# Neighbour max-pooling in layer 2: how the accumulator's clearing, the edge-limit signal and the pooling counts are synchronised

A Trainium2 kernel in raw Bass, reviewed for correctness before it was run.

## The reference

~~~python
import numpy as np
import jax
import jax.numpy as jnp
def _softmax(x, axis=-1):
    return jax.nn.softmax(x, axis=axis)
def _gelu(x):
    return jax.nn.gelu(x, approximate=True)
def _silu(x):
    return jax.nn.silu(x)
def _sigmoid(x):
    return jax.nn.sigmoid(x)
def _layernorm(x, axis=-1, eps=1e-05):
    m = jnp.mean(x, axis=axis, keepdims=True)
    v = jnp.var(x, axis=axis, keepdims=True)
    return (x - m) / jnp.sqrt(v + eps)
def _scatter_add(tgt, idx, src, axis=0):
    return tgt.at[idx].add(src)
def _segment_sum(src, seg, n):
    return jax.ops.segment_sum(src, seg, n)
kernel_name = 'mk_adj_preln_d4_adj_r2_c7b0a1'
def setup_inputs(seed: int=0):
    np.random.seed(seed)
    _w = jnp.asarray
    def _rec_inputs():
        import jax
        import jax.numpy as jnp
        _gk = jax.random.key(seed)
        x = -0.0005207 + 1.001 * jax.random.normal(jax.random.fold_in(_gk, 1), (8, 1024, 128), jnp.float32)
        _a = jax.random.bernoulli(jax.random.fold_in(_gk, 2), 0.0078125, (8, 1024, 1024))
        adj = _a.astype(jnp.int32)
        return (x, adj)
    x, adj = _rec_inputs()
    def _L0_gnn_setup():
        import jax, jax.numpy as jnp
        import numpy as np
        DIM = 128
        HEADS = 4
        B, N = (2, 2048)
        NEG = -1000000000.0
        EPS = 1e-05
        key = jax.random.key(seed)
        ks = jax.random.split(key, 12)
        s = 0.02
        inp = {'x': jax.random.normal(ks[0], (B, N, DIM), dtype=jnp.float32), 'adj': jax.random.randint(ks[1], (B, N, N), 0, 2, dtype=jnp.int32), 'Wq': jax.random.normal(ks[2], (DIM, DIM), dtype=jnp.float32) * s, 'bq': jnp.zeros((DIM,), jnp.float32), 'Wk': jax.random.normal(ks[3], (DIM, DIM), dtype=jnp.float32) * s, 'bk': jnp.zeros((DIM,), jnp.float32), 'Wv': jax.random.normal(ks[4], (DIM, DIM), dtype=jnp.float32) * s, 'bv': jnp.zeros((DIM,), jnp.float32), 'Wo': jax.random.normal(ks[5], (DIM, DIM), dtype=jnp.float32) * s, 'bo': jnp.zeros((DIM,), jnp.float32), 'gamma': jnp.ones((DIM,), jnp.float32), 'beta': jnp.zeros((DIM,), jnp.float32)}
        return inp
    _L0_gnn_all = _L0_gnn_setup()
    _L0_gnn_in = {k: v for k, v in _L0_gnn_all.items() if k in ('Wq', 'bq', 'Wk', 'bk', 'Wv', 'bv', 'Wo', 'bo', 'gamma', 'beta')}
    del _L0_gnn_all
    def _L1_gnn_setup():
        import jax, jax.numpy as jnp
        import numpy as np
        OUT = 128
        NUM_LAYERS = 3
        def _gru_cell(inp, h, w_ih, w_hh, b_ih, b_hh):
            gi = inp @ w_ih.T + b_ih
            gh = h @ w_hh.T + b_hh
            i_r, i_z, i_n = jnp.split(gi, 3, axis=-1)
            h_r, h_z, h_n = jnp.split(gh, 3, axis=-1)
            r = jax.nn.sigmoid(i_r + h_r)
            z = jax.nn.sigmoid(i_z + h_z)
            n = jnp.tanh(i_n + r * h_n)
            return (1.0 - z) * n + z * h
        key = jax.random.key(seed)
        ks = jax.random.split(key, 8)
        B, N, D = (32, 256, 128)
        x = jax.random.normal(ks[0], (B, N, D), dtype=jnp.float32)
        adj = jax.random.randint(ks[1], (B, N, N), 0, 2, dtype=jnp.int32)
        s = 1.0 / np.sqrt(OUT)
        weight = jax.random.uniform(ks[2], (NUM_LAYERS, OUT, OUT), jnp.float32, -s, s)
        w_ih = jax.random.uniform(ks[3], (3 * OUT, OUT), jnp.float32, -s, s)
        w_hh = jax.random.uniform(ks[4], (3 * OUT, OUT), jnp.float32, -s, s)
        b_ih = jax.random.uniform(ks[5], (3 * OUT,), jnp.float32, -s, s)
        b_hh = jax.random.uniform(ks[6], (3 * OUT,), jnp.float32, -s, s)
        return {'x': x, 'adj': adj, 'weight': weight, 'w_ih': w_ih, 'w_hh': w_hh, 'b_ih': b_ih, 'b_hh': b_hh}
    _L1_gnn_all = _L1_gnn_setup()
    _L1_gnn_in = {k: v for k, v in _L1_gnn_all.items() if k in ('weight', 'w_ih', 'w_hh', 'b_ih', 'b_hh')}
    del _L1_gnn_all
    def _L2_gnn_setup():
        import jax, jax.numpy as jnp
        import numpy as np
        B, N, C, OUT, S = (4, 1024, 128, 128, 25)
        DENSITY = 0.008
        key = jax.random.key(seed)
        kA, kX, kW = jax.random.split(key, 3)
        A = jax.random.bernoulli(kA, DENSITY, (B, N, N)).astype(jnp.int32)
        X = jax.random.normal(kX, (B, N, C), dtype=jnp.float32)
        W = jax.random.normal(kW, (2 * C, OUT), dtype=jnp.float32) * np.float32(1.0 / np.sqrt(2 * C))
        b = jnp.zeros((OUT,), dtype=jnp.float32)
        return {'A': A, 'X': X, 'W': W, 'b': b}
    _L2_gnn_all = _L2_gnn_setup()
    _L2_gnn_in = {k: v for k, v in _L2_gnn_all.items() if k in ('W', 'b')}
    del _L2_gnn_all
    def _L3_gnn_setup():
        import jax, jax.numpy as jnp
        import numpy as np
        BS, N, D, R = (16, 256, 128, 2)
        key = jax.random.key(seed)
        ks = jax.random.split(key, 9)
        s = 1.0 / np.sqrt(D)
        return {'encoded_spans': jax.random.normal(ks[0], (BS, N, D), dtype=jnp.float32), 'w_rel1': jax.random.normal(ks[1], (R, D, D), dtype=jnp.float32) * s, 'w_root1': jax.random.normal(ks[2], (D, D), dtype=jnp.float32) * s, 'b1': jnp.zeros((D,), dtype=jnp.float32), 'w_rel2': jax.random.normal(ks[3], (R, D, D), dtype=jnp.float32) * s, 'w_root2': jax.random.normal(ks[4], (D, D), dtype=jnp.float32) * s, 'b2': jnp.zeros((D,), dtype=jnp.float32), 'aug_adj': jax.random.randint(ks[5], (BS, N, N), 0, 16, dtype=jnp.int64), 'punct_graph': jax.random.randint(ks[6], (BS, N, N), 0, 16, dtype=jnp.int64)}
    _L3_gnn_all = _L3_gnn_setup()
    _L3_gnn_in = {k: v for k, v in _L3_gnn_all.items() if k in ('w_rel1', 'w_root1', 'b1', 'w_rel2', 'w_root2', 'b2')}
    del _L3_gnn_all
    return {'x': x, 'adj': adj, 'L0_gnn_Wq': _L0_gnn_in['Wq'], 'L0_gnn_bq': _L0_gnn_in['bq'], 'L0_gnn_Wk': _L0_gnn_in['Wk'], 'L0_gnn_bk': _L0_gnn_in['bk'], 'L0_gnn_Wv': _L0_gnn_in['Wv'], 'L0_gnn_bv': _L0_gnn_in['bv'], 'L0_gnn_Wo': _L0_gnn_in['Wo'], 'L0_gnn_bo': _L0_gnn_in['bo'], 'L0_gnn_gamma': _L0_gnn_in['gamma'], 'L0_gnn_beta': _L0_gnn_in['beta'], 'L1_gnn_weight': _L1_gnn_in['weight'], 'L1_gnn_w_ih': _L1_gnn_in['w_ih'], 'L1_gnn_w_hh': _L1_gnn_in['w_hh'], 'L1_gnn_b_ih': _L1_gnn_in['b_ih'], 'L1_gnn_b_hh': _L1_gnn_in['b_hh'], 'L2_gnn_W': _L2_gnn_in['W'], 'L2_gnn_b': _L2_gnn_in['b'], 'L3_gnn_w_rel1': _L3_gnn_in['w_rel1'], 'L3_gnn_w_root1': _L3_gnn_in['w_root1'], 'L3_gnn_b1': _L3_gnn_in['b1'], 'L3_gnn_w_rel2': _L3_gnn_in['w_rel2'], 'L3_gnn_w_root2': _L3_gnn_in['w_root2'], 'L3_gnn_b2': _L3_gnn_in['b2']}
def reference(x, adj, L0_gnn_Wq, L0_gnn_bq, L0_gnn_Wk, L0_gnn_bk, L0_gnn_Wv, L0_gnn_bv, L0_gnn_Wo, L0_gnn_bo, L0_gnn_gamma, L0_gnn_beta, L1_gnn_weight, L1_gnn_w_ih, L1_gnn_w_hh, L1_gnn_b_ih, L1_gnn_b_hh, L2_gnn_W, L2_gnn_b, L3_gnn_w_rel1, L3_gnn_w_root1, L3_gnn_b1, L3_gnn_w_rel2, L3_gnn_w_root2, L3_gnn_b2):
    import jax
    import jax.numpy as jnp
    def _L0_gnn_ref(x, adj, Wq, bq, Wk, bk, Wv, bv, Wo, bo, gamma, beta):
        import jax, jax.numpy as jnp
        import numpy as np
        DIM = 128
        HEADS = 4
        B, N = (2, 2048)
        NEG = -1000000000.0
        EPS = 1e-05
        Bx, Nx, C = x.shape
        H = HEADS
        D = C // H
        scale = D ** (-0.5)
        def proj(W, b):
            return (x @ W.T + b).reshape(Bx, Nx, H, D).transpose(0, 2, 1, 3)
        q = proj(Wq, bq)
        k = proj(Wk, bk)
        v = proj(Wv, bv)
        attn = jnp.einsum('bhnd,bhmd->bhnm', q, k) * scale
        attn = jnp.where(adj[:, None, :, :] == 0, NEG, attn)
        attn = jax.nn.softmax(attn, axis=-1)
        out = jnp.einsum('bhnm,bhmd->bhnd', attn, v)
        out = out.transpose(0, 2, 1, 3).reshape(Bx, Nx, C)
        out = out @ Wo.T + bo
        mu = jnp.mean(out, axis=-1, keepdims=True)
        var = jnp.var(out, axis=-1, keepdims=True)
        return (out - mu) * jax.lax.rsqrt(var + EPS) * gamma + beta
    def _L1_gnn_ref(x, adj, weight, w_ih, w_hh, b_ih, b_hh):
        import jax, jax.numpy as jnp
        import numpy as np
        OUT = 128
        NUM_LAYERS = 3
        def _gru_cell(inp, h, w_ih, w_hh, b_ih, b_hh):
            gi = inp @ w_ih.T + b_ih
            gh = h @ w_hh.T + b_hh
            i_r, i_z, i_n = jnp.split(gi, 3, axis=-1)
            h_r, h_z, h_n = jnp.split(gh, 3, axis=-1)
            r = jax.nn.sigmoid(i_r + h_r)
            z = jax.nn.sigmoid(i_z + h_z)
            n = jnp.tanh(i_n + r * h_n)
            return (1.0 - z) * n + z * h
        A = (adj != 0).astype(x.dtype)
        h = x
        L = weight.shape[0]
        for i in range(L):
            m = jnp.einsum('bnd,de->bne', h, weight[i])
            aggr = jnp.einsum('bst,bsd->btd', A, m)
            h = _gru_cell(aggr, h, w_ih, w_hh, b_ih, b_hh)
        return h
    def _L2_gnn_ref(A, X, W, b):
        import jax, jax.numpy as jnp
        import numpy as np
        B, N, C, OUT, S = (4, 1024, 128, 128, 25)
        DENSITY = 0.008
        mask = A != 0
        neg_inf = jnp.float32(-jnp.inf)
        pri = -jnp.arange(N, dtype=jnp.float32)
        scores = jnp.where(mask, pri, neg_inf)
        vals, idx = jax.lax.top_k(scores, S)
        valid = vals > neg_inf
        feats = jax.vmap(lambda x, i: x[i])(X, idx)
        feats = jnp.where(valid[..., None], feats, neg_inf)
        agg = feats.max(axis=2)
        degree = mask.sum(axis=-1)
        agg = jnp.where((degree <= S)[..., None], jnp.maximum(agg, 0.0), agg)
        h = jnp.concatenate([X, agg], axis=-1)
        out = jax.nn.relu(jnp.einsum('bnf,fo->bno', h, W) + b)
        return out
    def _L3_gnn_ref(encoded_spans, w_rel1, w_root1, b1, w_rel2, w_root2, b2, aug_adj, punct_graph):
        import jax, jax.numpy as jnp
        import numpy as np
        BS, N, D, R = (16, 256, 128, 2)
        mask_punct = (punct_graph == 1) & (aug_adj != 1)
        mask_aug = aug_adj == 1
        masks = jnp.stack([mask_punct, mask_aug]).astype(encoded_spans.dtype)
        deg = jnp.maximum(masks.sum(axis=2), 1.0)[..., None]
        def conv(x, w_rel, w_root, b):
            out = jnp.einsum('bnd,de->bne', x, w_root) + b
            for r in range(R):
                agg = jnp.einsum('bij,bid->bjd', masks[r], x) / deg[r]
                out = out + jnp.einsum('bjd,de->bje', agg, w_rel[r])
            return out
        h = jax.nn.elu(conv(encoded_spans, w_rel1, w_root1, b1))
        h = jax.nn.elu(conv(h, w_rel2, w_root2, b2))
        return h
    h = jnp.maximum(_layernorm(x, axis=-1), 0.0)
    x = x + _L0_gnn_ref(h, adj, L0_gnn_Wq, L0_gnn_bq, L0_gnn_Wk, L0_gnn_bk, L0_gnn_Wv, L0_gnn_bv, L0_gnn_Wo, L0_gnn_bo, L0_gnn_gamma, L0_gnn_beta)
    h = jnp.maximum(_layernorm(x, axis=-1), 0.0)
    x = x + _L1_gnn_ref(h, adj, L1_gnn_weight, L1_gnn_w_ih, L1_gnn_w_hh, L1_gnn_b_ih, L1_gnn_b_hh)
    h = jnp.maximum(_layernorm(x, axis=-1), 0.0)
    x = x + _L2_gnn_ref(adj, h, L2_gnn_W, L2_gnn_b)
    h = jnp.maximum(_layernorm(x, axis=-1), 0.0)
    x = x + _L3_gnn_ref(h, L3_gnn_w_rel1, L3_gnn_w_root1, L3_gnn_b1, L3_gnn_w_rel2, L3_gnn_w_root2, L3_gnn_b2, adj, adj)
    return x
_drawn_inputs = setup_inputs
def setup_inputs(seed=0):
    import zlib
    import numpy as np
    out = dict(_drawn_inputs(seed))
    spreads = {'L0_gnn_bq': (0.0, 0.8),
     'L0_gnn_bk': (0.0, 0.8),
     'L0_gnn_bv': (0.0, 0.1),
     'L0_gnn_bo': (0.0, 0.1),
     'L0_gnn_gamma': (1.0, 0.2),
     'L0_gnn_beta': (0.0, 0.1),
     'L2_gnn_b': (0.0, 0.1),
     'L3_gnn_b1': (0.0, 0.1),
     'L3_gnn_b2': (0.0, 0.1)}
    factors = {'L0_gnn_Wq': 8.0, 'L0_gnn_Wk': 8.0, 'L1_gnn_b_hh': 3.587}
    for name, (base, spread) in spreads.items():
        noise = np.random.default_rng([zlib.crc32(name.encode()), seed]).standard_normal(out[name].shape)
        drawn = base * np.exp(spread * noise) if base else spread * noise
        out[name] = jnp.asarray(drawn.astype(out[name].dtype))
    for name, factor in factors.items():
        out[name] = (out[name] * factor).astype(out[name].dtype)
    return out
~~~

## The kernel before

This version passed the check below.

Parts that the change does not touch are left out, as marked.

~~~python
import concourse.bass as bass
from concourse import mybir
from contextlib import ExitStack
P = 128
BATCH, NODES, DIM = 8, 1024, 128
TILES = NODES // P
HEADS = 4
HEAD = DIM // HEADS
HALF = 512
HALVES = NODES // HALF
PER_HALF = HALF // P
LAYERS = 3
CONVS = 2
GATES = 3
STEPS = TILES * HEADS
RING = 5
SLOTS = 25
BIG = 2.0 ** 100
EPS = 1e-5
NB = 3
def turn_table():
    names = []
# ... lines 23 to 42 left out
def program(nc, A, out):
    f32, f16, bf16 = mybir.dt.float32, mybir.dt.float16, mybir.dt.bfloat16
    i32 = mybir.dt.int32
    ALU = mybir.AluOpType
    ACT = mybir.ActivationFunctionType
    AX = mybir.AxisListType
    TURN = turn_table()
    ctx = ExitStack()
    with ctx:
        def sb(name, shape, dt):
            return ctx.enter_context(nc.sbuf_tensor(name, shape, dt))
        def sem(name):
            s = ctx.enter_context(nc.semaphore(name))
# ... lines 56 to 71 left out
        BQ, BK, BIH, BHH, BCONV = 0, 1, 2, 5, 8
        rows = sb("rows", [P, 5, DIM], f32)
        BV, BO, GAMMA, BETA, BPOOL = range(5)
        half_b = sb("half_b", [P, 3], f32)
        minus_half = sb("minus_half", [P, TILES], f32)
        ones_row = sb("ones_row", [P, NODES], f16)
        slotnum = sb("slotnum", [P, SLOTS + 1], f32)
        raw = sb("raw", [P, 2, NODES], i32)
        edge = sb("edge", [P, TILES, NODES], f16)
# ... lines 81 to 103 left out
        qk32 = [attU, rwide[:, :, :, :].rearrange("p a b c -> p (a b c)")]
        uT = sb("uT", [P, NODES], f32)
        gates = sb("gates", [P, 8, HALF], f32)
        R, X, Z, N = range(4)
# ... lines 108 to 114 left out
        slots_i = sb("slots_i", [1, TILES], i32)
        first_i = sb("first_i", [1, TILES], i32)
        outdeg = sb("outdeg", [P, TILES], f32)
        maxdeg = sb("maxdeg", [P, 1], f32)
# ... lines 119 to 122 left out
        S = ctx.enter_context(nc.psum_tensor("S", [P, NODES], f32))
        PT = ctx.enter_context(nc.psum_tensor("PT", [P, 2, HALF], f32))
        O = ctx.enter_context(nc.psum_tensor("O", [P, HALF], f32))
        G = ctx.enter_context(nc.psum_tensor("G", [P, NB, HALF], f32))
# ... lines 127 to 154 left out
        edgeT_ready, rank_ready, slots_summed, slots_known, table_ready = (
            sem("edgeT_ready"), sem("rank_ready"), sem("slots_summed"), sem("slots_known"), sem("table_ready"))
        limit_step, limited = sem("limit_step"), sem("limited")
        onehot_ready = [sem(f"onehot_ready{i}") for i in range(HALVES)]
        pooled = [sem(f"pooled{i}") for i in range(HALVES)]
        picked = [sem(f"picked{i}") for i in range(HALVES)]
        elu_dve, elu_act = sem("elu_dve"), sem("elu_act")
        stored = sem("stored")
        dve_small = sem("dve_small")
        with nc.Block() as block:
            LOADS = [(wq, A["wqT"]), (wk, A["wkT"]), (wv, A["wvT"]), (wo, A["woT"]), (wih, A["wihT"]),
# ... lines 166 to 172 left out
            def _(pool):
# ... lines 174 to 178 left out
                nc.gpsimd.memset(ones_row[:, :], 1.0)
                for k in range(SLOTS + 1):
                    nc.gpsimd.memset(slotnum[:, k:k + 1], float(k + 1))
                pool.wait_ge(ident_set, 3)
# ... lines 183 to 187 left out
            @block.tensor
            def _(pe):
                pe.wait_ge(const_loaded, 16 * len(LOADS))
                for layer in range(LAYERS):
                    nc.tensor.matmul(G[:, layer, 0:GATES * DIM], wmsgT[:, layer, :], wih[:, :],
# ... lines 193 to 206 left out
        def graph(b, block):
# ... lines 208 to 258 left out
            def _(act):
# ... lines 260 to 297 left out
                for layer in range(LAYERS):
                    for j in range(HALVES):
                        done(nc.scalar.activation(uT[:, j * HALF:(j + 1) * HALF], take(f"u{layer}_{j}"), ACT.Copy),
                             f"u{layer}_{j}")
                    for j in range(HALVES):
# ... lines 303 to 343 left out
            def _(pe):
                def fill(name):
                    i = TURN[name]
                    if i >= NB:
                        pe.wait_ge(drained[i % NB], i // NB)
                    return G[:, i % NB, :]
                def full(ins, name):
                    ins.then_inc(filled[TURN[name] % NB], 1)
                def wait_drained(name):
                    i = TURN[name]
                    pe.wait_ge(drained[i % NB], i // NB + 1)
                def to_T(names, src):
                    for j in range(HALVES):
# ... lines 357 to 360 left out
                def h_to_T(n):
                    pe.wait_ge(h_ready, n + 1)
                    to_T([f"hT{n}_{j}" for j in range(HALVES)], lambda t: h[:, t, :])
                def hT_stored(n):
# ... lines 365 to 389 left out
                def scores(s):
                    t, hd = s // HEADS, s % HEADS
                    if s:
                        pe.wait_ge(masked_ready, s)
                    for j in range(HALVES):
                        last = nc.tensor.matmul(S[:, j * HALF:(j + 1) * HALF], qs[:, hd, t * P:(t + 1) * P],
                                                ks[:, hd, j * HALF:(j + 1) * HALF], start=True, stop=True)
                    last.then_inc(scores_ready, 1)
                def turn_probs(s):
                    pe.wait_ge(probs_ready, s + 1)
                    for j in range(2):
                        if s:
                            pe.wait_ge(probT_ready[j], s)
                        for t in range(PER_HALF):
                            m = j * PER_HALF + t
# ... lines 405 to 407 left out
                def weigh(t):
                    for j in range(2):
                        pe.wait_ge(probT_ready[j], HEADS * (t + 1))
                    if t:
                        pe.wait_ge(sum_kept, t)
                    for m in range(TILES):
                        for hd in range(HEADS):
                            last = nc.tensor.matmul(O[HEAD * hd:HEAD * (hd + 1), 0:P],
                                                    v[:, m, HEAD * hd:HEAD * (hd + 1)],
                                                    probT[:, (t * HEADS + hd) % RING, m, :],
                                                    start=(m == 0), stop=(m == TILES - 1))
                    last.then_inc(summed, 1)
                pe.wait_ge(stacked, 16 * 2 * 4 * HEADS)
                for j in range(HALVES):
                    wait_drained(f"v_{j}")
                scores(0)
                for s in range(STEPS):
                    if s + 1 < STEPS:
                        scores(s + 1)
                    turn_probs(s)
                    if s % HEADS == 0 and s:
                        weigh(s // HEADS - 1)
                weigh(TILES - 1)
                pe.wait_ge(rwide_ready, 1)
                to_T([f"rinvT_{j}" for j in range(HALVES)],
                     lambda t: rwide[:, t, :, :].rearrange("p a b -> p (a b)"))
                for j in range(HALVES):
                    pe.wait_ge(att_ready, j + 1)
                    bank = fill(f"y_{j}")
                    for t in range(PER_HALF):
                        n = j * PER_HALF + t
                        last = nc.tensor.matmul(bank[:, t * P:(t + 1) * P], attU[:, n * P:(n + 1) * P], wo[:, :],
                                                start=True, stop=True)
                    full(last, f"y_{j}")
                h_to_T(1)
                hT_stored(1)
                for layer in range(LAYERS):
                    if layer == 0:
                        pe.wait_ge(low_ready, 1)
                        pe.wait_ge(edge_ready, TILES)
                    else:
                        for j in range(HALVES):
                            wait_drained(f"nat{layer - 1}_{j}")
                    gather([f"u{layer}_{j}" for j in range(HALVES)], edge)
                    for j in range(HALVES):
                        half = slice(j * HALF, (j + 1) * HALF)
                        wait_drained(f"u{layer}_{j}")
                        def gate(name, g, *sides):
                            bank = fill(f"{name}{layer}_{j}")
                            for k, (w, src) in enumerate(sides):
                                last = nc.tensor.matmul(bank, w[:, g * DIM:(g + 1) * DIM], src[:, half],
                                                        start=(k == 0), stop=(k == len(sides) - 1))
                            full(last, f"{name}{layer}_{j}")
                        wu = wgate[:, layer, :]
                        gate("r", 0, (wu, uT), (whh, hT))
                        gate("hn", 2, (whh, hT))
                        gate("in", 2, (wu, uT))
                        gate("z", 1, (wu, uT), (whh, hT))
                    for j in range(HALVES):
                        pe.wait_ge(dve_gate, (layer * HALVES + j + 1) * 4)
                        bank = fill(f"nat{layer}_{j}")
                        for t in range(PER_HALF):
                            n = j * PER_HALF + t
                            last = nc.tensor.transpose(bank[:, t * P:(t + 1) * P], hT[:, n * P:(n + 1) * P],
                                                       ident[:, :])
                        full(last, f"nat{layer}_{j}")
                h_to_T(2)
                pe.wait_ge(limited, 1)
                for t in range(TILES):
                    bank = fill(f"edgeT_{t}").bitcast(f16)
                    for n in range(TILES):
                        last = nc.tensor.transpose(bank[:, n * P:(n + 1) * P], edge[:, n, t * P:(t + 1) * P],
                                                   ident16[:, :])
                    full(last, f"edgeT_{t}")
                for t in range(TILES):
                    wait_drained(f"edgeT_{t}")
                    for j in range(HALVES):
                        bank = fill(f"rank_{t}_{j}")
                        full(nc.tensor.matmul(bank, upto[:, :], edgeT[:, t, j * HALF:(j + 1) * HALF],
                                              start=True, stop=True), f"rank_{t}_{j}")
                for t in range(TILES):
                    for j in range(HALVES):
                        wait_drained(f"rank_{t}_{j}")
                pe.wait_ge(table_ready, 2)
                pe.wait_ge(low_ready, 2)
                for t in range(TILES):
                    n_slots = pe.value_load(slots_i[0:1, t:t + 1], min_val=1, max_val=SLOTS)
                    first = pe.value_load(first_i[0:1, t:t + 1], min_val=0, max_val=SLOTS * TILES)
                    with pe.Fori(0, n_slots) as k:
                        for j in range(HALVES):
                            pe.wait_ge(onehot_ready[j], first + k + (t + 1))
                            pe.wait_ge(pooled[j], first + k)
                            nc.tensor.matmul(G[:, j, :], high[:, t, :], onehot[:, j * HALF:(j + 1) * HALF],
                                             start=True, stop=False)
                            nc.tensor.matmul(G[:, j, :], low[:, t, :], onehot[:, j * HALF:(j + 1) * HALF],
                                             start=False, stop=True).then_inc(picked[j], 1)
                hT_stored(2)
                total = pe.value_load(first_i[0:1, TILES - 1:TILES], min_val=0, max_val=SLOTS * TILES)
                for j in range(HALVES):
                    pe.wait_ge(pooled[j], total + n_slots)
                for j in range(HALVES):
                    bank = fill(f"pool_{j}")
                    for t in range(PER_HALF):
                        n = j * PER_HALF + t
                        o = bank[:, t * P:(t + 1) * P]
                        nc.tensor.matmul(o, hT[:, n * P:(n + 1) * P], wpool[:, 0, :], start=True, stop=False)
                        last = nc.tensor.matmul(o, uT[:, n * P:(n + 1) * P], wpool[:, 1, :], start=False, stop=True)
                    full(last, f"pool_{j}")
                pe.wait_ge(edge1_ready, TILES)
                h_to_T(3)
                for j in range(HALVES):
                    bank = fill(f"deg_{j}")
                    for t in range(TILES):
                        last = nc.tensor.matmul(bank, ones16[:, :], edge1[:, t, j * HALF:(j + 1) * HALF],
                                                start=(t == 0), stop=(t == TILES - 1))
                    full(last, f"deg_{j}")
                hT_stored(3)
                for c in range(CONVS):
                    if c == 0:
                        pe.wait_ge(low_ready, 3)
                    else:
                        for j in range(HALVES):
                            wait_drained(f"cnat{c - 1}_{j}")
                    gather([f"cu{c}_{j}" for j in range(HALVES)], edge1)
                    for j in range(HALVES):
                        wait_drained(f"cu{c}_{j}")
                        bank = fill(f"cy{c}_{j}")
                        half = slice(j * HALF, (j + 1) * HALF)
                        nc.tensor.matmul(bank, wroot[:, c, :], hT[:, half], start=True, stop=False)
                        full(nc.tensor.matmul(bank, wrel[:, c, :], uT[:, half], start=False, stop=True), f"cy{c}_{j}")
                    for j in range(HALVES):
                        pe.wait_ge(elu_dve, (c * HALVES + j) * 2 + 2)
                        bank = fill(f"cnat{c}_{j}")
                        for t in range(PER_HALF):
                            n = j * PER_HALF + t
                            last = nc.tensor.transpose(bank[:, t * P:(t + 1) * P], hT[:, n * P:(n + 1) * P],
                                                       ident[:, :])
                        full(last, f"cnat{c}_{j}")
            @block.vector
            def _(dve):
                def take(name):
                    i = TURN[name]
                    dve.wait_ge(filled[i % NB], i // NB + 1)
                    return G[:, i % NB, :]
                def done(ins, name):
                    ins.then_inc(drained[TURN[name] % NB], 1)
                small = [0]
                def link(ins):
                    small[0] += 1
                    ins.then_inc(dve_small, 1)
                    dve.wait_ge(dve_small, small[0])
                def own(*names):
                    for name in names:
                        i = TURN[name]
                        dve.wait_ge(drained[i % NB], i // NB + 1)
                def mean_and_rstd(n, src):
                    for t in range(TILES):
                        nc.vector.bn_stats(stats[:, t, :], src[:, t, :]).then_inc(stats_ready, 1)
                    for t in range(TILES):
                        dve.wait_ge(stats_ready, TILES * n + t + 1)
                        nc.vector.bn_aggr(meanvar[:, t, :], stats[:, t, :]).then_inc(meanvar_ready, 1)
                    dve.wait_ge(rstd_ready, n + 1)
                def normalise(dst, src):
                    for t in range(TILES):
                        last = nc.vector.tensor_scalar(dst[:, t, :], src[:, t, :], meanvar[:, t, 0:1],
                                                       rstd[:, t:t + 1], op0=ALU.subtract, op1=ALU.mult)
                    link(last)
                def layernorm_relu(norm, high_count):
                    mean_and_rstd(norm, x)
                    normalise(h, x)
                    nc.vector.tensor_scalar(h[:, :, :], h[:, :, :], 0.0, None, op0=ALU.max).then_inc(h_ready, 1)
                    if high_count:
                        dve.wait_ge(high_ready, high_count)
                        nc.vector.tensor_tensor(low[:, :, :], h[:, :, :], high[:, :, :],
                                                op=ALU.subtract).then_inc(low_ready, 1)
                for t in range(TILES):
                    dve.wait_ge(raw_loaded[t % 2], 16 * (t // 2 + 1))
                    nc.vector.tensor_scalar(edge[:, t, :], raw[:, t % 2, :], 0.0, None,
                                            op0=ALU.not_equal).then_inc(edge_ready, 1)
                dve.wait_ge(x_loaded, 16)
                layernorm_relu(0, 0)
                for i, name in enumerate("qk"):
                    for j in range(HALVES):
                        half = slice(j * HALF, (j + 1) * HALF)
                        nc.vector.tensor_scalar(qk32[i][:, half], take(f"{name}_{j}"), (HEAD ** -0.5, 1.0)[i],
                                                cols[:, BQ + i:BQ + i + 1], op0=ALU.mult,
                                                op1=ALU.add).then_inc(qk32_ready, 1)
# ... lines 595 to 610 left out
                    nc.vector.tensor_copy(probT[:, s % RING, PER_HALF:TILES, :],
                                          PT[:, 1, :].rearrange("p (t n) -> p t n", n=P)).then_inc(probT_ready[1], 1)
                def keep_sum(t):
                    dve.wait_ge(summed, t + 1)
                    nc.vector.tensor_copy(attU[:, t * P:(t + 1) * P], O[:, 0:P]).then_inc(sum_kept, 1)
                dve.wait_ge(barred_ready, TILES)
                for s in range(STEPS):
                    dve.wait_ge(scores_ready, s + 1)
                    if s >= 2:
                        dve.wait_ge(probs_ready, s - 1)
                    nc.vector.tensor_tensor_reduce(out=masked[:, s % 2, :], in0=S[:, :], in1=barred[:, s // HEADS, :],
                                                   scale=-1.0, scalar=3.0e38, op0=ALU.add, op1=ALU.min,
                                                   accum_out=negmax[:, s:s + 1]).then_inc(masked_ready, 1)
                    if s >= 1:
                        keep_turned(s - 1)
                    if s % HEADS == 2 and s > HEADS:
                        keep_sum(s // HEADS - 1)
                keep_turned(STEPS - 1)
                keep_sum(TILES - 1)
                dve.wait_ge(probs_ready, STEPS)
                link(nc.vector.reciprocal(rinv[:, :], rowsum[:, :]))
                nc.vector.tensor_copy(rwide[:, :, :, :].rearrange("p a b c -> p (a b) c"),
                                      rinv[:, :].unsqueeze(2).to_broadcast([P, STEPS, HEAD])).then_inc(rwide_ready, 1)
                dve.wait_ge(sum_kept, TILES)
                for j in range(HALVES):
                    half = slice(j * HALF, (j + 1) * HALF)
                    bank = take(f"rinvT_{j}")
                    nc.vector.tensor_tensor(attU[:, half], attU[:, half], bank, op=ALU.mult).then_inc(att_ready, 1)
                    dve.wait_ge(att_ready, j + 1)
                    dve.sem_inc(drained[TURN[f"rinvT_{j}"] % NB], 1)
                for j in range(HALVES):
                    done(nc.vector.tensor_tensor(
                        h[:, j * PER_HALF:(j + 1) * PER_HALF, :],
                        take(f"y_{j}").rearrange("p (t c) -> p t c", c=DIM),
                        rows[:, BO:BO + 1, :].to_broadcast([P, PER_HALF, DIM]), op=ALU.add), f"y_{j}")
                own("y_0", "y_1")
                mean_and_rstd(1, h)
                normalise(h, h)
                link(nc.vector.tensor_tensor(h[:, :, :], h[:, :, :],
                                             rows[:, GAMMA:GAMMA + 1, :].to_broadcast([P, TILES, DIM]), op=ALU.mult))
                link(nc.vector.tensor_tensor(h[:, :, :], h[:, :, :],
                                             rows[:, BETA:BETA + 1, :].to_broadcast([P, TILES, DIM]), op=ALU.add))
                link(nc.vector.tensor_tensor(x[:, :, :], x[:, :, :], h[:, :, :], op=ALU.add))
                layernorm_relu(2, 1)
                for layer in range(LAYERS):
                    for j in range(HALVES):
                        g = 4 * j
                        half = slice(j * HALF, (j + 1) * HALF)
                        step = (layer * HALVES + j) * 4
                        i = TURN[f"hn{layer}_{j}"]
                        dve.wait_ge(drained[i % NB], i // NB + 1)
                        nc.vector.scalar_tensor_tensor(gates[:, g + X, :], gates[:, g + R, :], 1.0, gates[:, g + X, :],
                                                       op0=ALU.add, op1=ALU.mult).then_inc(dve_gate, 1)
                        dve.wait_ge(dve_gate, step + 1)
                        done(nc.vector.tensor_tensor(gates[:, g + X, :], gates[:, g + X, :], take(f"in{layer}_{j}"),
                                                     op=ALU.add), f"in{layer}_{j}")
                        dve.wait_ge(act_gate, layer * HALVES + j + 1)
                        nc.vector.tensor_tensor(gates[:, g + R, :], hT[:, half], gates[:, g + N, :],
                                                op=ALU.subtract).then_inc(dve_gate, 1)
                        dve.wait_ge(dve_gate, step + 2)
                        nc.vector.scalar_tensor_tensor(gates[:, g + R, :], gates[:, g + Z, :], 1.0, gates[:, g + R, :],
                                                       op0=ALU.add, op1=ALU.mult).then_inc(dve_gate, 1)
                        dve.wait_ge(dve_gate, step + 3)
                        nc.vector.scalar_tensor_tensor(hT[:, half], gates[:, g + R, :], 0.5, gates[:, g + N, :],
                                                       op0=ALU.mult, op1=ALU.add).then_inc(dve_gate, 1)
                    for j in range(HALVES):
                        bank = take(f"nat{layer}_{j}").rearrange("p (t c) -> p t c", c=DIM)
                        tiles = slice(j * PER_HALF, (j + 1) * PER_HALF)
                        if layer < LAYERS - 1:
                            dve.wait_ge(high_ready, 2 + HALVES * layer + j)
                            done(nc.vector.tensor_tensor(low[:, tiles, :], bank, high[:, tiles, :], op=ALU.subtract),
                                 f"nat{layer}_{j}")
                        else:
                            done(nc.vector.tensor_tensor(x[:, tiles, :], x[:, tiles, :], bank, op=ALU.add),
                                 f"nat{layer}_{j}")
                own(f"nat{LAYERS - 1}_0", f"nat{LAYERS - 1}_1")
                dve.wait_ge(maxdeg_ready, 1)
                link(nc.vector.tensor_copy(maxdeg_i[:, :], maxdeg_all[0:1, :]))
                most = dve.value_load(maxdeg_i[0:1, 0:1], min_val=0, max_val=NODES)
                with dve.If(most > SLOTS):
                    for t in range(TILES):
                        nc.vector.tensor_tensor_scan(count[:, :], ones_row[:, :], edge[:, t, :], 0.0, ALU.mult,
                                                     ALU.add).then_inc(limit_step, 1)
                        dve.wait_ge(limit_step, 2 * t + 1)
                        nc.vector.scalar_tensor_tensor(edge[:, t, :], count[:, :], float(SLOTS), edge[:, t, :],
                                                       op0=ALU.is_le, op1=ALU.mult).then_inc(limit_step, 1)
                        dve.wait_ge(limit_step, 2 * t + 2)
                nc.vector.memset(uT[:, :], 0.0).then_inc(limited, 1)
                layernorm_relu(3, 2 + HALVES * (LAYERS - 1))
                for t in range(TILES):
                    for j in range(HALVES):
                        here = edgeT[:, t, j * HALF:(j + 1) * HALF]
                        done(nc.vector.tensor_tensor_reduce(out=here, in0=take(f"rank_{t}_{j}"), in1=here, scale=1.0,
                                                            scalar=0.0, op0=ALU.mult, op1=ALU.max,
                                                            accum_out=maxrank[:, t, j:j + 1]), f"rank_{t}_{j}")
                for t in range(TILES):
                    own(f"rank_{t}_0", f"rank_{t}_1")
                nc.vector.tensor_tensor(slots_f[:, :], maxrank[:, :, 0], maxrank[:, :, 1],
                                        op=ALU.max).then_inc(slots_summed, 1)
                dve.wait_ge(slots_known, 1)
                link(nc.vector.tensor_scalar(slots_all[0:1, :], slots_all[0:1, :], 1.0, None, op0=ALU.max))
                link(nc.vector.tensor_tensor_scan(first_f[:, :], ones_row[0:1, 0:TILES], slots_all[0:1, :], 0.0,
                                                  ALU.mult, ALU.add))
                nc.vector.tensor_copy(slots_i[:, :], slots_all[0:1, :]).then_inc(table_ready, 1)
                nc.vector.tensor_tensor(first_i[:, :], first_f[:, :], slots_all[0:1, :],
                                        op=ALU.subtract).then_inc(table_ready, 1)
                dve.wait_ge(table_ready, 2)
                dve.wait_ge(limited, 1)
                for t in range(TILES):
                    n_slots = dve.value_load(slots_i[0:1, t:t + 1], min_val=1, max_val=SLOTS)
                    first = dve.value_load(first_i[0:1, t:t + 1], min_val=0, max_val=SLOTS * TILES)
                    for j in range(HALVES):
                        if t:
                            dve.wait_ge(picked[j], first)
                            dve.wait_ge(onehot_ready[j], first + t)
                        nc.vector.tensor_scalar(onehot[:, j * HALF:(j + 1) * HALF],
                                                edgeT[:, t, j * HALF:(j + 1) * HALF], slotnum[:, 0:1], None,
                                                op0=ALU.is_equal).then_inc(onehot_ready[j], 1)
                    with dve.Fori(0, n_slots) as k:
                        for j in range(HALVES):
                            half = slice(j * HALF, (j + 1) * HALF)
                            dve.wait_ge(picked[j], first + k + 1)
                            dve.wait_ge(onehot_ready[j], first + k + (t + 1))
                            nc.vector.tensor_scalar(onehot[:, half], edgeT[:, t, half],
                                                    slotnum[:, bass.ds(k + 1, 1)], None,
                                                    op0=ALU.is_equal).then_inc(onehot_ready[j], 1)
                            dve.wait_ge(pooled[j], first + k)
                            nc.vector.tensor_tensor(uT[:, half], uT[:, half], G[:, j, :],
                                                    op=ALU.max).then_inc(pooled[j], 1)
                for j in range(HALVES):
                    bank = take(f"pool_{j}").rearrange("p (t c) -> p t c", c=DIM)
                    tiles = slice(j * PER_HALF, (j + 1) * PER_HALF)
                    done(nc.vector.tensor_tensor(h[:, tiles, :], bank,
                                                 rows[:, BPOOL:BPOOL + 1, :].to_broadcast([P, PER_HALF, DIM]),
                                                 op=ALU.add), f"pool_{j}")
                own("pool_0", "pool_1")
                link(nc.vector.scalar_tensor_tensor(x[:, :, :], h[:, :, :], 0.0, x[:, :, :], op0=ALU.max, op1=ALU.add))
                layernorm_relu(4, 3 + HALVES * (LAYERS - 1))
                for j in range(HALVES):
                    half = slice(j * HALF, (j + 1) * HALF)
                    done(nc.vector.tensor_scalar(degrec[:, half], take(f"deg_{j}"), 1.0, None, op0=ALU.max), f"deg_{j}")
                own("deg_0", "deg_1")
                link(nc.vector.reciprocal(degrec[:, :], degrec[:, :]))
                for c in range(CONVS):
                    bias = cols[:, BCONV + c:BCONV + c + 1]
                    for j in range(HALVES):
                        half = slice(j * HALF, (j + 1) * HALF)
                        done(nc.vector.tensor_tensor(uT[:, half], take(f"cu{c}_{j}"), degrec[:, half], op=ALU.mult),
                             f"cu{c}_{j}")
                    for j in range(HALVES):
                        half = slice(j * HALF, (j + 1) * HALF)
                        bank = take(f"cy{c}_{j}")
                        nc.vector.tensor_scalar(gates[:, 2 * j, :], bank, bias, 0.0, op0=ALU.add,
                                                op1=ALU.min).then_inc(elu_dve, 1)
                        done(nc.vector.tensor_scalar(gates[:, 2 * j + 1, :], bank, bias, 0.0, op0=ALU.add,
                                                     op1=ALU.max), f"cy{c}_{j}")
                        own(f"cy{c}_{j}")
                        dve.wait_ge(elu_act, c * HALVES + j + 1)
                        nc.vector.scalar_tensor_tensor(hT[:, half], gates[:, 2 * j, :], -1.0, gates[:, 2 * j + 1, :],
                                                       op0=ALU.add, op1=ALU.add).then_inc(elu_dve, 1)
                    for j in range(HALVES):
                        bank = take(f"cnat{c}_{j}").rearrange("p (t c) -> p t c", c=DIM)
                        tiles = slice(j * PER_HALF, (j + 1) * PER_HALF)
                        if c < CONVS - 1:
                            dve.wait_ge(high_ready, 4 + HALVES * (LAYERS - 1) + HALVES * c + j)
                            done(nc.vector.tensor_tensor(low[:, tiles, :], bank, high[:, tiles, :], op=ALU.subtract),
                                 f"cnat{c}_{j}")
                        else:
                            done(nc.vector.tensor_tensor(x[:, tiles, :], x[:, tiles, :], bank, op=ALU.add),
                                 f"cnat{c}_{j}")
        with nc.Fori(0, BATCH) as b:
            with nc.Block() as block:
                graph(b, block)
            nc.all_engine_barrier(sems_to_clear=range(sems[0].num, sems[-1].num + 1))
def kernel(**inputs):
    import numpy as np
    import concourse.bacc as bacc
    from concourse.bass_utils import run_bass_kernel_spmd
    a = {n: np.asarray(v) for n, v in inputs.items()}
    def column_blocks(v):
        return v.reshape(-1, 128).T
    layout = {
        "x": a["x"], "adj": a["adj"],
        "wqT": a["L0_gnn_Wq"].T, "wkT": a["L0_gnn_Wk"].T, "wvT": a["L0_gnn_Wv"].T, "woT": a["L0_gnn_Wo"].T,
        "wihT": a["L1_gnn_w_ih"].T, "whhT": a["L1_gnn_w_hh"].T,
        "wmsgT": a["L1_gnn_weight"].transpose(2, 0, 1),
        "wpool": a["L2_gnn_W"].reshape(2, 128, 128).transpose(1, 0, 2),
        "wroot": np.stack([a["L3_gnn_w_root1"], a["L3_gnn_w_root2"]], 1),
        "wrel": np.stack([a["L3_gnn_w_rel1"][1], a["L3_gnn_w_rel2"][1]], 1),
        "cols": np.concatenate([column_blocks(a[n]) for n in (
            "L0_gnn_bq", "L0_gnn_bk", "L1_gnn_b_ih", "L1_gnn_b_hh", "L3_gnn_b1", "L3_gnn_b2")], 1),
        "rows": np.broadcast_to(np.stack([a[n] for n in (
            "L0_gnn_bv", "L0_gnn_bo", "L0_gnn_gamma", "L0_gnn_beta", "L2_gnn_b")]), (128, 5, 128)),
    }
    nc = bacc.Bacc("TRN2", target_bir_lowering=False, num_devices=1)
    arrays, args = {}, {}
    for name, v in layout.items():
        v = np.ascontiguousarray(v)
        arrays[f"in_{name}_dram"] = v
        args[name] = nc.dram_tensor(f"in_{name}_dram", v.shape, mybir.dt.from_np(v.dtype), kind="ExternalInput").ap()
    out = nc.dram_tensor("out_0_dram", (BATCH, NODES, DIM), mybir.dt.float32, kind="ExternalOutput").ap()
    program(nc, args, out)
    r = run_bass_kernel_spmd(nc, [arrays], core_ids=[0])
    return r.results[0]["out_0_dram"]
~~~

## The change

The pooling accumulator `uT` is now cleared one half at a time, and each clear counts as the first increment of `pooled[j]`, so each half's pooling chain starts from its own clear. `limited` then only says that the edge matrix is in its final form, and the Vector engine raises it directly after the conditional block. All waits on `pooled` move up by one. The lower bounds of the loaded slot offsets are tightened to `t` and `TILES - 1`, because every tile owns at least one slot.

~~~diff
--- before.py
+++ after.py
@@ -491,21 +491,21 @@
                 pe.wait_ge(table_ready, 2)
                 pe.wait_ge(low_ready, 2)
                 for t in range(TILES):
                     n_slots = pe.value_load(slots_i[0:1, t:t + 1], min_val=1, max_val=SLOTS)
-                    first = pe.value_load(first_i[0:1, t:t + 1], min_val=0, max_val=SLOTS * TILES)
+                    first = pe.value_load(first_i[0:1, t:t + 1], min_val=t, max_val=SLOTS * TILES)
                     with pe.Fori(0, n_slots) as k:
                         for j in range(HALVES):
                             pe.wait_ge(onehot_ready[j], first + k + (t + 1))
-                            pe.wait_ge(pooled[j], first + k)
+                            pe.wait_ge(pooled[j], first + (k + 1))
                             nc.tensor.matmul(G[:, j, :], high[:, t, :], onehot[:, j * HALF:(j + 1) * HALF],
                                              start=True, stop=False)
                             nc.tensor.matmul(G[:, j, :], low[:, t, :], onehot[:, j * HALF:(j + 1) * HALF],
                                              start=False, stop=True).then_inc(picked[j], 1)
                 hT_stored(2)
-                total = pe.value_load(first_i[0:1, TILES - 1:TILES], min_val=0, max_val=SLOTS * TILES)
-                for j in range(HALVES):
-                    pe.wait_ge(pooled[j], total + n_slots)
+                total = pe.value_load(first_i[0:1, TILES - 1:TILES], min_val=TILES - 1, max_val=SLOTS * TILES)
+                for j in range(HALVES):
+                    pe.wait_ge(pooled[j], total + n_slots + 1)
                 for j in range(HALVES):
                     bank = fill(f"pool_{j}")
                     for t in range(PER_HALF):
                         n = j * PER_HALF + t
@@ -694,9 +694,11 @@
                         dve.wait_ge(limit_step, 2 * t + 1)
                         nc.vector.scalar_tensor_tensor(edge[:, t, :], count[:, :], float(SLOTS), edge[:, t, :],
                                                        op0=ALU.is_le, op1=ALU.mult).then_inc(limit_step, 1)
                         dve.wait_ge(limit_step, 2 * t + 2)
-                nc.vector.memset(uT[:, :], 0.0).then_inc(limited, 1)
+                dve.sem_inc(limited, 1)
+                for j in range(HALVES):
+                    nc.vector.memset(uT[:, j * HALF:(j + 1) * HALF], 0.0).then_inc(pooled[j], 1)
                 layernorm_relu(3, 2 + HALVES * (LAYERS - 1))
                 for t in range(TILES):
                     for j in range(HALVES):
                         here = edgeT[:, t, j * HALF:(j + 1) * HALF]
@@ -714,12 +716,11 @@
                 nc.vector.tensor_copy(slots_i[:, :], slots_all[0:1, :]).then_inc(table_ready, 1)
                 nc.vector.tensor_tensor(first_i[:, :], first_f[:, :], slots_all[0:1, :],
                                         op=ALU.subtract).then_inc(table_ready, 1)
                 dve.wait_ge(table_ready, 2)
-                dve.wait_ge(limited, 1)
                 for t in range(TILES):
                     n_slots = dve.value_load(slots_i[0:1, t:t + 1], min_val=1, max_val=SLOTS)
-                    first = dve.value_load(first_i[0:1, t:t + 1], min_val=0, max_val=SLOTS * TILES)
+                    first = dve.value_load(first_i[0:1, t:t + 1], min_val=t, max_val=SLOTS * TILES)
                     for j in range(HALVES):
                         if t:
                             dve.wait_ge(picked[j], first)
                             dve.wait_ge(onehot_ready[j], first + t)
@@ -733,9 +734,9 @@
                             dve.wait_ge(onehot_ready[j], first + k + (t + 1))
                             nc.vector.tensor_scalar(onehot[:, half], edgeT[:, t, half],
                                                     slotnum[:, bass.ds(k + 1, 1)], None,
                                                     op0=ALU.is_equal).then_inc(onehot_ready[j], 1)
-                            dve.wait_ge(pooled[j], first + k)
+                            dve.wait_ge(pooled[j], first + (k + 1))
                             nc.vector.tensor_tensor(uT[:, half], uT[:, half], G[:, j, :],
                                                     op=ALU.max).then_inc(pooled[j], 1)
                 for j in range(HALVES):
                     bank = take(f"pool_{j}").rearrange("p (t c) -> p t c", c=DIM)
~~~

## The check

The check is the build for the chip, then a run in the instruction-level simulator with its race detector on. The run must end, and the outputs must be finite and agree with the reference within bounds. The ways it can end:

A. it passes
B. a data race: two accesses to the same memory (SBUF, PSUM or DRAM) that nothing orders, a PSUM bank conflict among them
C. a semaphore race: a wait that different increments can meet, or an increment or clear that is not ordered with a wait and can change what the wait sees
D. deadlock or hang: instructions wait on each other for ever, whether the build finds the cycle, the simulator stops, or the run times out
E. NaN or inf turns up in an output or on the way
F. wrong values: finite, but they differ from the reference by more than the check allows
G. a read of memory that was never written or still holds another tile's data, or an access out of bounds
H. the build refuses the kernel: no space, an operand or instruction that the hardware rules do not allow, or a check of the builder such as low-precision accumulation
I. the chip stops the program with an error

## The review, before the run

**`limited` as a bare increment.** A sequencer increment does not prove that earlier engine work has finished; the Trainium skill's PSUM page says this of a trailing nop. Here `dve.sem_inc(limited, 1)` follows the `If`. Each trip inside that block ends with `dve.wait_ge(limit_step, 2 * t + 2)`, so every write to `edge` has completed when the block is left. If the branch is not taken, `edge` holds the values signalled by `edge_ready`, and PE already waits `pe.wait_ge(edge_ready, TILES)`. The kernel uses the same form for `rinvT` (`wait_ge(att_ready, ...)`, then `sem_inc`). PE also passes `h_to_T(2)` first, which needs the third `h_ready`, issued after this increment. Safe.

**`uT`: clear against earlier users.** The last readers are the GRU gate matmuls. The Vector engine reaches the clear only after taking `nat2_0` and `nat2_1`, which PE issues after those gates, and after `own(...)`. The position is unchanged. The two memsets cover columns 0..511 and 512..1023, all of `uT`.

**`uT`: clear against the first max.** The dropped `dve.wait_ge(limited, 1)` used to order this pair. The Trainium skill's VectorE page says that program order alone does not make a same-engine read-after-write safe, so a wait or an explicit drain must still stand between the two. One such wait is `dve.wait_ge(pooled[j], first + (k + 1))`. At t=0, k=0, `first` is 0 and the wait is for 1, which only the memset of that half can supply. Each later max waits for its predecessor.

**`pooled` counts.** Take slot counts 3 and 2 for tiles 0 and 1.
- The clear gives 1. Tile 0 waits for 1, 2, 3 and leaves 4.
- Tile 1 has `first` = 3, waits for 4, 5 and leaves 6.
- PE waits for the same values before overwriting `G[:, j, :]`, so the previous max has read the bank.
- At the end `total + n_slots + 1` is one clear plus all slots, which is exactly the final value.

The first max cannot supply the count of 1: it waits for that count itself, and for `picked[j]` 1, which PE gives only after its own wait on `pooled`. No wait can be met by a different increment.

**Deadlock.** PE's first trip needs `onehot_ready` 1 and `pooled` 1. Both come from Vector instructions ahead of the loop that do not depend on `picked`. In trip k the Vector engine waits for `picked` = `first + k + 1`, which PE gives after `pooled` = `first + k + 1`, already reached. There is no cycle.

**`onehot`.** Tile t sees `first + t` earlier increments plus k+1, matching `first + k + (t + 1)`. Unchanged.

**Bounds.** `slots_all` is raised to at least 1 before the scan, and `first_i` is the inclusive sum minus the own count, so `first_i[t] >= t` and the last is at least 7. The new `min_val` values hold. The largest wait by bounds is 200 + 25 + 1 = 226, below the 232 that the `onehot_ready` waits already allow.

**Final read of `uT`.** PE waits for both halves' final counts before the `pool_` matmuls. The next writer is the convolution, after the pooled result has been consumed.

**Clears between graphs.** The counters are cleared at the barrier. The memset increments are waited on by both PE and Vector, and `limited` is raised by the Vector sequencer itself and waited on by PE.

**Numerics.** Same zero seed, same maxima.

**Least trust.** The operand form `first + (k + 1)`, a register plus an expression, where the old code wrote `first + k`. `bass.ds(k + 1, 1)` shows that the inner part is accepted. A second doubt is a wait on `limited` or `pooled` in the omitted code, where a user of `uT` or of the banks `G[:, j, :]` could be hurt; between the clear and the convolution the visible code shows only the max and the `pool_` matmuls as users of `uT`.

Chances: A 91%, B 2%, C 2%, D 2%, E 0.3%, F 0.7%, G 0.5%, H 1%, I 0.5%.

Forecast: A

## The result

The version passed the check.

## Which parts matter

Each of these was run through the same check:

- the change without its part at lines 499 to 499 (from `pe.wait_ge(pooled[j], first + k)`) of the kernel before: failed with a data race ("PsumBankConflict: PSUM bank conflict (core 0): PE WRITE(G) and the earlier DVE READ(G) both use PSUM bank 5, partitions 0-31, and nothing orders them: the earlier instruction is DVE instruction #321 and engine PE is only synchronized with DVE instructions through #320. Two engines may not access one 2048-byte PSUM bank within the same 32-partition quadrant at the same time, reads included and whether or not their bytes overlap (here partitions 0-127 on DVE and 0-127 on PE): the bank is one single-ported RAM per partition and the hardware does not arbitra")
- the change without its part at lines 505 to 507 (from `total = pe.value_load(first_i[0:1, TILES - 1:TILES], min_val=0, max_va`) of the kernel before: failed with a data race ("PsumBankConflict: PSUM bank conflict (core 0): PE WRITE(G) and the earlier DVE READ(G) both use PSUM bank 6, partitions 0-31, and nothing orders them: the earlier instruction is DVE instruction #513 and engine PE is only synchronized with DVE instructions through #509. Two engines may not access one 2048-byte PSUM bank within the same 32-partition quadrant at the same time, reads included and whether or not their bytes overlap (here partitions 0-127 on DVE and 0-127 on PE): the bank is one single-ported RAM per partition and the hardware does not arbitra")
- the change without its part at lines 698 to 698 (from `nc.vector.memset(uT[:, :], 0.0).then_inc(limited, 1)`) of the kernel before: deadlocked ("DeadlockException: Deadlock detected! / simulate(): machine quiescent with 20 timeline(s) still parked — deadlock: /   core 0 I-1819: parked on DeviceAcquire { device: Engine { engine: PE, component: WAIT_STAGE }, role: OTHER, parts: DeviceParts { mask: 65535, mode: 0 } }")

## Why

**The version passed.** Each half now has one chain of counts. The clear of `uT` gives `pooled[j]` the count 1, and every max adds one. After m maxima the value is m + 1, so all three waits on `pooled` in the printed code rise by one. Three runs with a part left out show that the producer and two of the waits must move together.

**The bank `G[:, j, :]` inside the loop.** PE overwrites it on every trip, and the Vector max must have read the previous sum by then. What holds PE back is `pe.wait_ge(pooled[j], first + (k + 1))`. Take t = 0, k = 1. The wait is for 2, which needs the clear and the max of trip 0.

With the old `first + k` it would be for 1, which the clear alone gives. The wait on `onehot_ready[j]` does not help, since the Vector engine issues the next `onehot` before its max. The run without this part failed with a PsumBankConflict on bank 5: PE is synchronized through Vector instruction #320 and the reader is #321. That fits an `onehot` write followed by its half's max.

**The same banks after the loop.** `pe.wait_ge(pooled[j], total + n_slots + 1)` waits for the final value. Without the `+ 1` it is met one max too early. That run failed on bank 6, with PE synchronized through #509 and the reader at #513. A gap of four fits the four Vector instructions of one loop trip. The `pool_` matmuls also read `uT`, which the same wait protects; the tool reported the bank first.

**The clear as a producer.** `nc.vector.memset(uT[:, j * HALF:(j + 1) * HALF], 0.0).then_inc(pooled[j], 1)` must exist for the raised waits. With the old memset, `pooled[0]` stays at 0. In PE order, `pe.wait_ge(pooled[j], first + (k + 1))` stands before the matmul that raises `picked[0]`. In Vector order, `dve.wait_ge(picked[j], first + k + 1)` stands before the max, then the only instruction in the printed code that raises `pooled[0]`. PE waits for the Vector max and the Vector engine waits for PE's matmul. The run deadlocked; its printed message names a parked PE wait stage, and the cycle comes from the code.

**The clear against the first max.** Two paths through `pooled[j]` order them. One is the Vector wait on `pooled[j]`. The other goes through PE: `picked[j]` reaches 1 only after a matmul that waited for `pooled[j]` to reach 1. By reading, the Vector wait therefore repeats what PE's wait already gives. No run with the Vector wait at its old value is shown.

**`limited`.** `dve.sem_inc(limited, 1)` says nothing about engine work by itself. Where the branch is taken, it is sound because each trip in the `If` ends with `dve.wait_ge(limit_step, 2 * t + 2)`.

**Not settled.** The edges are drawn with probability 1/128 over 1024 nodes, a mean of 8. If `maxdeg` is a row degree, as its name suggests, a value above 25 is very unlikely. The taken branch of the `If` was then probably not exercised. No run of the `min_val` bounds alone is shown either.

## On a chip

The pass rests on the inputs that the check used and on the simulator's ordering rules, and no chip run is shown. If a degree above 25 occurs on a chip, `sem_inc(limited, 1)` depends on the `limit_step` waits, because the Trainium skill's PSUM page says that an increment by the sequencer alone does not signal completed engine work.

## The review in hindsight

The forecast was right. The deciding step was the `pooled` count with slot counts 3 and 2: the clear gives 1, each wait names the value left by the previous max, and the final wait equals the final value. The left-out runs broke where that count would break: two waits one too low, and a first count that never comes.

One argument was narrower than the code. The review said that the dropped `dve.wait_ge(limited, 1)` "used to order this pair" and that a wait or an explicit drain must still stand between the two, and in that paragraph it named only the Vector wait on `pooled[j]`; its paragraph on the counts does mention PE's wait. PE's own wait, followed by `picked[j]`, already orders the clear before the first max. In the version before, `pe.wait_ge(limited, 1)` did the same. The conclusion does not change. The runs show that neither PE wait can keep its old value; no run of the Vector wait is shown.

The doubt about the form `first + (k + 1)` is closed by the passing build and run.

## What to carry to other kernels

When a new increment is put in front of an existing count, list every wait on that semaphore, in the loop and after it, and work out its value with small numbers. A wait left one too low can be met while the last access is still in flight; waits raised without the new increment may never end. Where a sequencer raises a semaphore by itself, look for the wait before it that proves the engine work is done.
